# A change to a kernel

A Trainium2 kernel in raw Bass. Each change is traced through the code before it is run; then its result is given, and at the end why.

## The inputs

From the reference program:

~~~python
kernel_name = 'mk_recurrent_d1_jaxref_r4_b4a310'
~~~

The reference program's inputs, by name, type and shape:

~~~text
L0_attn_x: float32 [8, 512, 512]
L0_attn_Wq: float32 [512, 512]
L0_attn_Wk: float32 [512, 512]
L0_attn_Wv: float32 [512, 512]
L0_attn_Wo: float32 [512, 512]
L0_ffn_w_fc: float32 [2048, 512]
L0_ffn_w_proj: float32 [512, 2048]
~~~

## The kernel

This version passes the check below. Parts that the changes do not touch are left out, as marked.

~~~python
import itertools
from contextlib import ExitStack
import concourse.bass as bass
from concourse import mybir
F32 = mybir.dt.float32
F16 = mybir.dt.float16
BF16 = mybir.dt.bfloat16
ALU = mybir.AluOpType
ACT = mybir.ActivationFunctionType
AX_X = mybir.AxisListType.X
P = 128
NB, S, D = 8, 512, 512
H, DK = 16, 32
NF = DK // 2
F = 4 * D
NT = S // P
ND = D // P
FC = F // P
HS = P // NF
GH = P // DK
NG = H // GH
KS = 3 * DK
SPLITS = 3
KM = KS + SPLITS
# ... lines 25 to 47 left out
OUT_BESIDE_SCORES = (NT - OUT_EARLY) * OUT_MATMULS
BIAS_DVE = 4
LN_STEPS = 9
# ... lines 51 to 57 stand in the diff
DW = D + 2
DOWN_BESIDE_SCORES = (NT - 1) * DOWN_MATMULS
EXP_COLS = [sum(n * ((i + 1) * P + 412) if i else 940 for i, _, n in ROUNDS[:r + 1]) for r in range(NR)]
# ... lines 61 to 73 left out
LAST_BANKS = (0, 1, 2, 3)
# ... lines 75 to 77 left out
def program(nc, x, w_q, w_k, w_v, w_o, w_fc, w_proj, rope_cos, rope_sin, out, norm_row):
    with ExitStack() as ctx:
        def sb(name, shape, dt):
            return ctx.enter_context(nc.sbuf_tensor(name, shape, dt))
        def sem(name):
            return ctx.enter_context(nc.semaphore(name))
        qkT = sb("qkT", [P, 2, 2, ND, 2, 2, P], F16)
        voT = sb("voT", [P, 2, 2, ND, D], F16)
        fcT = sb("fcT", [P, ND, F], F16)
        proj_ones = sb("proj_ones", [P, FC, DW], F16)
        projT = proj_ones[:, :, 1:D + 1]
# ... lines 89 to 92 left out
        arena_f = arena[:].rearrange("p a b c -> p (a b c)")
# ... lines 94 to 115 left out
        split_buf = sb("split_buf", [P, 2, 4, S], F16)
# ... lines 117 to 129 left out
        ident16 = sb("ident16", [P, P], F16)
        ident32 = sb("ident32", [P, P], F32)
# ... lines 132 to 136 left out
        ln = sb("ln", [P, 8, NT], F32)
# ... lines 138 to 141 left out
        w_part = ln[:].rearrange("p k t -> p (k t)")[:, 0:2 * N_ABS]
        w_all = sb("w_all", [P, 6], F32)
        scl = sb("scl", [P, 20], F32)
        raw_attn = [gate_f[:, 0:ND * D].rearrange("p (c d) -> p c d", c=ND), ctxT[:].rearrange("p a b t -> p (a b t)").bitcast(F32).rearrange("p (a t) -> p a t", a=ND),
# ... lines 146 to 153 stand in the diff
        banks = ctx.enter_context(nc.psum_tensor("banks", [P, 8, 512], F32))
        banks_f = banks[:].rearrange("p b c -> p (b c)")
        banks16 = banks[:].rearrange("p b c -> p (b c)").bitcast(F16).rearrange("p (b c) -> p b c", b=8)
        st_region = [banks[:, 0:3, :].rearrange("p b c -> p (b c)"), banks[:, 3:6, :].rearrange("p b c -> p (b c)")]
        w_dma = [sem(f"w_dma{i}") for i in range(6)]
        tab_dma, ones_dma = sem("tab_dma"), sem("ones_dma")
        consts = sem("consts")
# ... lines 161 to 168 stand in the diff
        last_x_dma, last_ready = sem("last_x_dma"), sem("last_ready")
        first_x_dma = [sem(f"first_x_dma{t}") for t in range(NT)]
        resid_dma = [sem("resid_dma0"), sem("resid_dma1")]
        stack_dma = [sem("stack_dma0"), sem("stack_dma1")]
        bn_ready, mv_ready, ln_step = sem("bn_ready"), sem("mv_ready"), sem("ln_step")
        xhat_ready, row_dma, rows_dma = sem("xhat_ready"), sem("row_dma"), sem("rows_dma")
        xT_ps, xhi_ready, xlo_ready = sem("xT_ps"), sem("xhi_ready"), sem("xlo_ready")
        rope_row_ready = sem("rope_row_ready")
        qk_ps, rope_prod_ready, rope_sum_ready = sem("qk_ps"), sem("rope_prod_ready"), sem("rope_sum_ready")
# ... lines 178 to 197 left out
        S_Q, S_K, S_V, S_O, INV, EXP_SCALE, SVO = 0, 1, 2, 3, 4, 8, 9
        G_FC, G_PROJ, INV_G, DIV, INV_DIV, BIT_EPS_G, HALF_GP, MINUS_LIFT = 10, 11, 12, 13, 15, 17, 18, 19
        def col(c):
            return scl[:, c:c + 1]
        units = [("attn", m, o) for m in (2, 0, 1) for o in range(ND)]
        n_first = len(units)
        units += [("fc", o) for o in range(0, FC, 2)]
        units += [("proj", o, f) for o in (0, 2, 1, 3) for f in range(0, 4, 2)]
        n_tern = len(units) - n_first
        units += [("attn", 3, o) for o in range(ND)]
# ... lines 208 to 231 stand in the diff
            if unit[0] == "fc":
                return raw_fc[:, unit[1]:unit[1] + 2, :].rearrange("p o d -> p (o d)")
            return raw_proj[:, unit[1], unit[2] * 512:(unit[2] + 2) * 512]
        block = ctx.enter_context(nc.Block())
        @block.sync
        def _(sp):
            def load_weight(raw, w, n):
                sp.dma_start(raw, w.rearrange("(c p) d -> p c d", p=P)).then_inc(w_dma[n], 16)
            for t in range(NT):
                sp.dma_start(x_sb[:, t, :], x[0].rearrange("(t p) d -> t p d", p=P)[t]).then_inc(first_x_dma[t], 16)
            load_weight(raw_attn[2], w_v, 2)
            load_weight(raw_attn[0], w_q, 0)
# ... lines 244 to 250 stand in the diff
                sp.dma_start(resid[:, t % 2, :], x[b].rearrange("(t p) d -> t p d", p=P)[t]).then_inc(resid_dma[t % 2], 16)
            def store_result(b):
                for t in range(NT):
                    sp.wait_ge(result_ready, b * NT + t + 1)
                    sp.dma_start(out[b].rearrange("(t p) d -> t p d", p=P)[t], result[:, t, :]).then_inc(out_dma, 16)
                    if t + 2 < NT:
                        load_resid(b, t + 2)
            def store_norms(b):
                sp.wait_ge(ln_ready, b + 1)
                for t in range(NT):
                    sp.dma_start(norm_row[t * P:(t + 1) * P], norm_c[:, t:t + 1]).then_inc(row_dma, 16)
            def spread_norms(b, first=False):
                sp.wait_ge(row_dma, b * NT * 16 + NT * 16)
                if not first:
                    sp.wait_ge(invT_ready, b)
                sp.dma_start(norm_rows, norm_row.partition_broadcast(P)).then_inc(rows_dma, 16)
            def body(b, first=False, last=False):
                if not first:
                    load_resid(b - 1, 0)
                    load_resid(b - 1, 1)
                    if b == 1:
                        sp.wait_ge(xT_ps, 2 * NT)
                        load_weight(raw_attn[3], w_o, 3)
                for pair in range(4):
                    stack, heads = (q_stack, k_stack)[pair // 2], slice(HS * (pair % 2), HS * (pair % 2 + 1))
# ... lines 276 to 282 stand in the diff
                    sp.wait_ge(rot_lo_ready, b * 8 + 2 * pair + 2)
                    order = ((0, 0, 1), (0, 1, 0))[pair // 2]
                    for third, part in enumerate(order):
                        for half in range(2):
                            row = third * DK + half * NF
                            sp.dma_start(stack[row:row + NF, heads, :], split_buf[:, pair % 2, 2 * part + half, :]
                                         ).then_inc(stack_dma[pair % 2], 16)
                def load_next():
                    sp.dma_start(x_sb, x[b + 1].rearrange("(t p) d -> p t d", p=P)).then_inc(x_dma, 16)
# ... lines 292 to 295 left out
                sp.wait_ge(maxT_ready, b + 1)
                sp.dma_start(q_stack[KS:KM, :, :], maxT[:, :]).then_inc(max_dma, 16)
                if not last:
# ... lines 299 to 304 stand in the diff
            for b in range(1, NB - 1):
                body(b)
            body(NB - 1, last=True)
            sp.wait_ge(sums_read, 2 * NB)
            sp.dma_start(xhat, x[NB - 1].rearrange("(t p) d -> p t d", p=P)).then_inc(last_x_dma, 16)
            for t in range(NT):
                if t == 0:
                    sp.wait_ge(result_ready, (NB - 1) * NT + 1)
                else:
                    sp.wait_ge(last_ready, t)
                sp.dma_start(out[NB - 1].rearrange("(t p) d -> t p d", p=P)[t], result[:, t, :]).then_inc(out_dma, 16)
            sp.wait_ge(out_dma, NB * NT * 16)
        @block.tensor
        def _(pe):
# ... lines 319 to 335 stand in the diff
                pe.matmul(banks[:, bank, 0:P], w_all[:, m:m + 1].broadcast_to([P, P]), ident32[:], start=True, stop=True).then_inc(w_max_all, 1)
            def add_magnitudes(m):
                pe.wait_ge(w_abs_ready, m + 1)
# ... lines 339 to 345 stand in the diff
            def three_products(out_ap, hi_lo, n, key):
                for c in range(n):
                    for k, (a, r) in enumerate(((0, 0), (0, 1), (1, 0))):
                        lhs, rhs = hi_lo(a, r, c)
                        mm = pe.matmul(out_ap, lhs, rhs, start=(c == 0 and k == 0), stop=(c == n - 1 and k == 2))
                return mm
# ... lines 352 to 358 left out
            def late_out_projection(b):
                for t in range(OUT_EARLY, NT):
                    if t >= 2:
                        pe.wait_ge(scaled_ready, b * NT + t - 1)
                    for c in range(NG):
                        for k, (a, r) in enumerate(((0, 0), (0, 1), (1, 0))):
                            mm = pe.matmul(banks[:, 7 - t % 2, :], ctxT[:, a, c, t * P:(t + 1) * P], voT[:, 1, r, c, :],
                                           start=(c == 0 and k == 0), stop=(c == NG - 1 and k == 2))
                            if c == NG - 1 and k == 2:
                                mm.then_inc(wo_ps, 1)
                            yield
            def turn_tokens(b, t, first=False):
                if t == 0 and not first:
# ... lines 372 to 378 stand in the diff
            def last_out_products(b, t, groups):
                for c in groups:
                    for k, (a, r) in enumerate(((0, 0), (0, 1), (1, 0))):
                        mm = pe.matmul(banks[:, LAST_BANKS[t], :], ctxT[:, a, c, t * P:(t + 1) * P], voT[:, 1, r, c, :],
                                       start=(c == 0 and k == 0), stop=(c == NG - 1 and k == 2))
                return mm
# ... lines 385 to 389 left out
                for t in range(NT):
                    last_out_products(b, t, range(NG - 1, NG)).then_inc(wo_ps, 1)
            def body(b, first=False, last=False):
# ... lines 393 to 415 stand in the diff
                                       ND, "qk").then_inc(qk_ps, 1)
                        for u in TURNS_AFTER_QK[2 * pair + half] if first else []:
                            turn_weights(u, u + 1)
                        if first and (pair, half) == (1, 0):
                            add_magnitudes(0)
# ... lines 421 to 427 stand in the diff
                    i, h0, n = ROUNDS[r]
                    if S_BANKS[r % NSB] in UP_BANKS and r < NSB:
                        pe.wait_ge(sq_ready, b * FC + UP_END[S_BANKS[r % NSB]])
                    if r == 0:
                        for s in stack_dma:
                            pe.wait_ge(s, (b + 1) * 192)
                        pe.wait_ge(rope_prod_ready, b * 16 + 16)
# ... lines 435 to 448 left out
                    pe.matmul(diagonal, ident16[:], mask, start=False, stop=True).then_inc(s_ps, 1)
                for f in range(FC):
                    if f < 2:
                        pe.wait_ge(v_ready, b * NT + 4 - f)
                    elif f < NUB:
                        pe.wait_ge(rope_prod_ready, b * 16 + 12)
# ... lines 455 to 461 stand in the diff
                                           start=(c == 0 and part == 0), stop=(c == ND - 1 and part == 1))
                    mm.then_inc(fc_ps, 1)
                    for u in TURNS_IN_UP.get(f, []) if first else []:
                        turn_weights(u, u + 1)
                    if first and f == 0:
                        add_magnitudes(1)
                    if FC - EARLY <= f < FC - 1:
                        score_round(f - (FC - EARLY))
                def down():
                    for h in range(N_HALF):
# ... lines 472 to 475 left out
                        if h == 0:
                            pe.wait_ge(sq_ready, b * FC + FC - 2)
# ... lines 478 to 485 left out
                        for f in range(FC):
                            if h == 0:
                                pe.wait_ge(hid_lo_ready, b * FC + f + 1)
                            for part in range(2):
                                mm = pe.matmul(banks[:, DOWN_BANKS[h % 3], 0:cols.stop - cols.start],
# ... lines 491 to 496 left out
                    for part in range(2):
                        for f in range(FC):
                            mm = pe.matmul(banks[:, 7, :], hid[:, part, f, S - P:S], projT[:, f, :],
# ... lines 500 to 520 left out
                for i in range(NT):
                    mm = pe.transpose(banks16[0:SPLITS * H, 1, i * P:(i + 1) * P],
# ... lines 523 to 529 left out
                for t in range(NT):
                    mm = pe.matmul(banks[:, 6, D // 2 + 2 + t:D // 2 + 3 + t], sq_sum[:, t * P:(t + 1) * P], ones32[:], start=True, stop=True)
# ... lines 532 to 537 left out
                def scores(h):
# ... lines 539 to 547 left out
                    for j in (0, 1, 3, 2):
                        at, n = KEY_COLS[j], S - j * P
                        mm = pe.matmul(ps[:, at:at + n], k_stack[0:KM, h, j * P:(j + 1) * P], q_stack[0:KM, h, j * P:S],
                                       start=True, stop=True)
                    mm.then_inc(st_ps, 1)
                def turn_inverses():
                    pe.wait_ge(inv_split, b + 1)
                    pe.wait_ge(centred, b * NT + 1)
                    for i in range(NT):
                        mm = pe.transpose(banks16[0:SPLITS * H, 6, i * P:(i + 1) * P],
                                          inv_parts[:, i].rearrange("p s h -> p (s h)"), ident16[:])
                    mm.then_inc(invT_ps, 1)
                def weigh(g, j):
# ... lines 561 to 575 left out
                    for k in range(GH):
                        head = GH * g + k
                        mm = pe.matmul(banks[k * DK:(k + 1) * DK, 6, j * P:S], v_sb[:, j, head * DK:(head + 1) * DK],
                                       probs[:, g % 2, k, at:at + n], start=(j == 0), stop=(j == NT - 1),
                                       tile_position=(0, k * DK))
                    if j == NT - 1:
                        mm.then_inc(pv_ps, 1)
                for g in range(NG + 1):
                    for k in range(GH):
# ... lines 585 to 597 left out
                        if g == NG and not last:
                            if k == 0:
                                for t in range(3):
                                    turn_tokens(b + 1, t)
                            if k == 1:
# ... lines 603 to 616 stand in the diff
            body(NB - 1, last=True)
            last_out_projection(NB - 1)
        @block.scalar
        def _(act):
            def keep_weights(u):
                unit = units[u]
                act.wait_ge(w_turned, u + 1)
                if unit[0] != "attn":
# ... lines 625 to 650 stand in the diff
                                     accum_out=w_part[:, N_ABS * m + k:N_ABS * m + k + 1]).then_inc(w_abs_part, 1)
# ... lines 652 to 681 stand in the diff
                        if half == 0 and pair >= 2:
                            act.wait_ge(stack_dma[pair % 2], b * 192 + 96)
                        if half == 0 and pair == 0 and not first:
                            act.wait_ge(ctx_lo, b * NG)
                        nc.scalar.copy(split_buf[:, pair % 2, half, :], rope_sum[:, pair % 2, half, :]).then_inc(rot_hi_ready, 1)
                for pair in range(3):
                    for k in PROJ_SUMS_BEFORE_ROPE[pair] if first else []:
                        sum_magnitudes(1, k)
                    for n, u in enumerate(KEPT_BEFORE_ROPE[pair] if first else []):
                        keep_weights(u)
                        if pair == 2 and n == 1:
                            for k in range(5, N_ABS):
                                sum_magnitudes(1, k)
                    for u in OUT_KEPT_BEFORE_ROPE[pair] if b == 1 else []:
                        keep_weights(u)
                    split_rotated(pair)
                nc.scalar.preload_act_table(ACT.Gelu)
# ... lines 699 to 705 stand in the diff
                    nc.scalar.activation(dst, banks[:, UP_BANKS[f % NUB], :], ACT.Square, scale=col(INV_G)).then_inc(sq_ready, 1)
                for f in range(FC):
                    act.wait_ge(fc_ps, b * FC + f + 1)
                    up = banks[:, UP_BANKS[f % NUB], :]
                    nc.scalar.activation(up, up, ACT.Gelu, scale=col(G_FC)).then_inc(gelu_ready, 1)
                    for u in KEPT_IN_UP.get(f, []) if first else []:
                        keep_weights(u)
# ... lines 713 to 718 left out
                if first:
                    act.wait_ge(rowsum_ps, 1)
                    nc.scalar.copy(w_rowsum[:], banks[:, 6, :]).then_inc(rowsum_kept, 1)
                for r, (i, h0, n) in enumerate(ROUNDS):
                    keys = (i + 1) * P
                    if r in SHORT:
                        act.wait_ge(shifted, b * len(SHORT) + SHORT.index(r) + 1)
                        block = banks[:, S_BANKS[r % NSB], 0:n * keys]
                        nc.scalar.activation(block, block, ACT.Exp, scale=col(EXP_SCALE)).then_inc(short_exp, 1)
                    else:
# ... lines 729 to 732 left out
                        for k in range(n):
                            block = banks[:, S_BANKS[r % NSB], k * keys:(k + 1) * keys]
                            mm = nc.scalar.activation(block, block, ACT.Exp, scale=col(EXP_SCALE),
                                                      bias=exp_bias[:, i, h0 + k:h0 + k + 1],
# ... lines 737 to 744 left out
                def split_context(g):
                    act.wait_ge(ctx_ready, b * NG + g + 1)
                    nc.scalar.copy(ctxT[:, 0, g, :], ctx_f32[:, g % 2, :]).then_inc(ctx_hi, 1)
                for h in range(H):
# ... lines 749 to 754 left out
                    nc.scalar.activation(probs[:, g % 2, h % GH, :], st_region[h % 2][:, 0:PROBS], ACT.Exp,
                                         scale=col(EXP_SCALE)).then_inc(probs_ready, 1)
# ... lines 757 to 761 left out
                for t in range(NT):
                    act.wait_ge(centred, b * NT + NT)
                    nc.scalar.activation(tanh_sb[:, t, :], gate[:, t, :], ACT.Tanh,
                                         scale=gate_scale[:, 0, t:t + 1]).then_inc(tanh_ready, 1)
                split_context(3)
            body(0, first=True)
            for b in range(1, NB - 1):
                body(b)
            body(NB - 1, last=True)
        @block.vector
        def _(dve):
            def largest(m):
                dve.wait_ge(w_dma[m], 16)
                nc.vector.tensor_reduce(w_all[:, m:m + 1], raw_attn[m].rearrange("p c d -> p (c d)"), AX_X, ALU.max,
                                        apply_absolute_value=True).then_inc(w_max_ready, 1)
# ... lines 777 to 790 stand in the diff
                    dve.wait_ge(w_abs_dve, N_ABS - ABS_ACT)
                nc.vector.tensor_reduce(w_all[:, 4 + m:5 + m], w_part[:, N_ABS * m:N_ABS * (m + 1)], AX_X, ALU.add).then_inc(w_abs_ready, 1)
            def ffn_scales(m):
# ... lines 794 to 800 left out
                if m == 0:
                    step(3, nc.vector.reciprocal(col(INV_G), gamma))
                    step(4, nc.vector.scalar_tensor_tensor(col(BIT_EPS_G), col(INV_G), BIT_EPS, col(INV_G), ALU.mult, ALU.mult))
                else:
                    step(3, nc.vector.tensor_scalar(col(HALF_GP), gamma, 0.5, None, ALU.mult))
                nc.vector.reciprocal(col(INV_DIV + m), col(DIV + m)).then_inc(divisors, 1)
# ... lines 807 to 813 stand in the diff
            def scale_of(k, m, bank, floor):
                at = 3 * k + (k == 3)
                dve.wait_ge(w_max_all, k + 1)
                attn_step(at + 1, nc.vector.tensor_reduce(col(m), banks[:, bank, 0:P], AX_X, ALU.max))
                attn_step(at + 2, nc.vector.tensor_scalar(col(m), col(m), floor, None, ALU.max))
                attn_step(at + 3, nc.vector.reciprocal(col(INV + m), col(m)))
            def out_weights():
                largest(3)
                scale_of(3, 3, 6, 1e-30)
# ... lines 823 to 830 stand in the diff
                                        AX_X, ALU.add, apply_absolute_value=True).then_inc(w_abs_dve, 1)
            def first_weights():
# ... lines 833 to 865 stand in the diff
                    dve.wait_ge(first_x_dma[t], 16)
                elif t == 0:
# ... lines 868 to 877 left out
            def split_parts(parts, value, factor, ready, count, done):
# ... lines 879 to 884 left out
                nc.vector.tensor_tensor(parts[:, :, 2, :], part_rest[:], parts[:, :, 1, :], ALU.subtract).then_inc(done, 1)
            def scale_by_gate(b, sums, tiles, final=False):
# ... lines 887 to 889 left out
                for t in tiles:
                    dve.wait_ge(wo_ps, b * NT + t + 1)
                    nc.vector.scalar_tensor_tensor(result[:, t, :], banks[:, LAST_BANKS[t] if final else 7 - t % 2, :],
                                                   gate_scale[:, 1, t:t + 1], gate[:, t, :], ALU.mult, ALU.mult).then_inc(scaled_ready, 1)
                    if final and t:
# ... lines 895 to 903 stand in the diff
                for t in tiles:
                    dve.wait_ge(xhi_ready, b * NT + t + 1)
                    tile = xT[:, :, :, t * P:(t + 1) * P]
                    nc.vector.tensor_tensor(tile[:, 1], banks[:, X_BANKS[t], :].rearrange("p (c n) -> p c n", c=ND), tile[:, 0],
                                            ALU.subtract).then_inc(xlo_ready, 1)
            def rope_rows(b):
                dve.wait_ge(rows_dma, b * 16 + 16)
                for k in (1, 0):
                    nc.vector.tensor_tensor(rope_row[:, k, :], norm_rows, rope_tab[:, k, :], ALU.mult).then_inc(rope_row_ready, 1)
            def body(b, first=False, last=False):
# ... lines 914 to 916 left out
                for pair in range(4):
# ... lines 918 to 922 left out
                    for k, (half, table) in enumerate(((0, 0), (1, 1), (0, 1), (1, 0))):
                        nc.vector.tensor_tensor(rope_prods[:, k, :], banks[:, 2 + 2 * (pair % 2) + half, :], rope_row[:, table, :],
                                                ALU.mult).then_inc(rope_prod_ready, 1)
                    if pair >= 2:
                        dve.wait_ge(rot_lo_ready, b * 8 + 2 * (pair - 2) + 2)
                    dve.wait_ge(rope_prod_ready, b * 16 + 4 * pair + 4)
                    for half, op in enumerate((ALU.subtract, ALU.add)):
                        nc.vector.tensor_tensor(rope_sum[:, pair % 2, half, :], rope_prods[:, 2 * half, :], rope_prods[:, 2 * half + 1, :],
# ... lines 931 to 933 left out
                    if pair == 3 and first:
                        total_magnitudes(1)
# ... lines 936 to 941 stand in the diff
                    i, h0, n = ROUNDS[r]
                    return banks[:, S_BANKS[r % NSB], 0:n * (i + 1) * P].rearrange("p (h k) -> p h k", h=n)
                def maxima(r):
# ... lines 945 to 947 left out
                    if 1 <= r <= BIAS_DVE:
                        bi, bh, bn_ = ROUNDS[r - 1]
                        dve.wait_ge(max_ready, b * NR + r)
                        nc.vector.tensor_scalar(exp_bias[:, bi, bh:bh + bn_], row_max[:, bi, bh:bh + bn_], col(EXP_SCALE), -1.0,
                                                ALU.mult, ALU.mult).then_inc(exp_bias_dve, 1)
                    if r in SHORT:
                        dve.wait_ge(max_ready, b * NR + r + 1)
                        nc.vector.tensor_tensor(scores_of(r), scores_of(r),
                                                row_max[:, i, h0:h0 + n].unsqueeze(2).broadcast_to([P, n, P]),
                                                ALU.subtract).then_inc(shifted, 1)
                    if r - SUM_LAG in SHORT:
                        i, h0, n = ROUNDS[r - SUM_LAG]
                        dve.wait_ge(short_exp, b * len(SHORT) + SHORT.index(r - SUM_LAG) + 1)
# ... lines 961 to 967 stand in the diff
                    dve.wait_ge(hid_hi_ready, b * FC + f + 1)
                    nc.vector.scalar_tensor_tensor(hid[:, 1, f, :], up, col(INV_G), hid[:, 0, f, :],
                                                   ALU.mult, ALU.subtract).then_inc(hid_lo_ready, 1)
                    for u in MADE_AFTER_UP.get(f, []) if first else []:
                        round_weights(u)
                    if f >= FC - EARLY:
# ... lines 974 to 985 left out
                nc.vector.tensor_copy(maxT[:, :], banks16[0:SPLITS * H, 1, 0:S]).then_inc(maxT_ready, 1)
# ... lines 987 to 992 left out
                nc.vector.tensor_scalar(sums[:, 0:2], gate_sum[:, 0:2, 0], 1.0 / F, None, ALU.mult).then_inc(sums_read, 1)
# ... lines 994 to 1058 left out
        def _(pool):
# ... lines 1060 to 1107 left out
            def normalise(b, first=False):
                for _ in normalise_steps(b, first):
                    pass
# ... lines 1111 to 1182 left out
def kernel(**inputs):
# ... lines 1184 to 1191 left out
    for name, a in named:
        arrays[f"in_{name}_dram"] = a
        args.append(nc.dram_tensor(f"in_{name}_dram", a.shape, _mybir.dt.from_np(a.dtype), kind="ExternalInput").ap())
    args.append(nc.dram_tensor("out_0_dram", (NB, S, D), F32, kind="ExternalOutput").ap())
    args.append(nc.dram_tensor("norm_row", (S,), F32, kind="Internal").ap())
# ... lines 1197 to 1199 left out
~~~

## The check

Each version is built for the chip and then run in the instruction-level simulator with its race detector on. The run must end, and the outputs must be finite and agree with the reference within bounds. A version can fail by a data race, a semaphore race, a deadlock, NaN or inf, wrong values, a read of memory that it has not written, or a refusal by the build. The simulator fills memory that was never written with NaN and refuses most reads of bytes that still belong to an earlier tile.

## Change 1, to the kernel above

~~~diff
--- before.py
+++ after.py
@@ -51,7 +51,7 @@
 LN_EARLY = 6
 IN_BANK_1 = LONG.index(max(r for r in range(NR) if S_BANKS[r % NSB] == 1)) + 1
 N_ABS = 8
-ABS_ACT = 3
+ABS_ACT = 6
 DOWN_MATMULS = 2 * FC
 DOWN_BANKS = (7, 5, 6)
 N_HALF = 2 * (NT - 1)
@@ -146,8 +146,6 @@
                     v_sb[:], xhat]
         raw_fc = stacks[:].rearrange("p a h t -> p (a h t)").bitcast(F32).rearrange("p (c d) -> p c d", c=FC)
         raw_proj = arena_f[:, 0:8192].rearrange("p (c d) -> p c d", c=ND)
-        rings = [split_buf[:].rearrange("p a (b s) t -> p (a b) s t", s=2),
-                 arena_f[:, 0:2048].bitcast(F16).rearrange("p (b s t) -> p b s t", b=4, s=2)]
         rounded = [gate_f[:, 0:NT * D].rearrange("p (s c) -> p s c", s=2),
                    ctxT[:].rearrange("p a b t -> p (a b t)").bitcast(F32).rearrange("p (s c) -> p s c", s=2)]
         magnitudes = resid[:].rearrange("p a t -> p (a t)")
@@ -161,8 +159,10 @@
         w_max_ready, w_max_all = sem("w_max_ready"), sem("w_max_all")
         w_abs_part, w_abs_dve, w_abs_ready, w_abs_all = sem("w_abs_part"), sem("w_abs_dve"), sem("w_abs_ready"), sem("w_abs_all")
         attn_scl_step, ffn_scl_step = sem("attn_scl_step"), sem("ffn_scl_step")
-        w_hi_ready, w_unit_ready = sem("w_hi_ready"), sem("w_unit_ready")
-        w_turned, w_kept = sem("w_turned"), sem("w_kept")
+        fc_dma = [sem("fc_dma0"), sem("fc_dma1")]
+        attn_hi, attn_kept = sem("attn_hi"), sem("attn_kept")
+        w_unit_ready, w_turned, tern_kept = sem("w_unit_ready"), sem("w_turned"), sem("tern_kept")
+        first_xhat = sem("first_xhat")
         divisors = sem("divisors")
         rowsum_ps, rowsum_kept = sem("rowsum_ps"), sem("rowsum_kept")
         x_dma, out_dma, max_dma = sem("x_dma"), sem("out_dma"), sem("max_dma")
@@ -208,24 +208,35 @@
         n_units = len(units)
         fu = [n_first + k for k in range(n_tern)]
         ou = [n_first + n_tern + k for k in range(ND)]
-        TURNS_AFTER_V = [[4], [5], [6], [7]]
-        TURNS_AFTER_QK = [[8, 9], [10, 11], [], [], fu[0:2], fu[2:3], fu[3:4], fu[4:5]]
+        TURNS_AFTER_V = [[4], [5], [6], [7, 8]]
+        FC_SUMS_AFTER_V = [(), (0,), (1,), (2,)]
+        TURNS_AFTER_QK = [[9, 10], [11], [], [], fu[0:2], fu[2:3], fu[3:4], fu[4:5]]
         TURNS_IN_UP = {0: fu[5:7], 1: fu[7:8], 2: fu[8:10], 3: fu[10:11], 4: fu[11:12], 6: fu[12:13], 7: fu[13:14], 8: fu[14:15], 9: fu[15:16]}
         MADE_AFTER_ROPE = [fu[0:2], fu[2:5], fu[5:8], fu[8:12]]
         MADE_AFTER_UP = {3: fu[12:13], 4: fu[13:14], 5: fu[14:15], 6: fu[15:16]}
-        PROJ_SUMS_BEFORE_ROPE = [(), (0, 1, 2), (3, 4), ()]
+        PROJ_SUMS_BEFORE_ROPE = [(), (0, 1), (2, 3, 4), ()]
         KEPT_BEFORE_ROPE = [[], fu[0:2], fu[2:5], []]
         KEPT_IN_UP = {0: fu[5:7], 1: fu[7:8], 2: fu[8:10], 3: fu[10:11], 4: fu[11:12], 6: fu[12:13], 7: fu[13:14], 8: fu[14:15], 9: fu[15:16]}
         OUT_TURNS_AFTER_QK = [[], ou[0:1], ou[1:2], ou[2:3], ou[3:4], [], [], []]
         OUT_KEPT_BEFORE_ROPE = [ou[0:1], ou[1:3], ou[3:4], []]
         def turn_bank(u):
-            if u < 3:
-                return (6, 7, 5)[u]
+            if u < ND:
+                return (6, 7, 5, 4)[u]
             if n_first <= u < n_first + n_tern:
                 return 6 if u % 2 == n_first % 2 else 0 if u < n_first + 4 else 3
-            return 6 + (u + 1) % 2
-        def ring(u):
-            return rings[u >= n_first][:, u % 4]
+            return 6 + u % 2
+        def attn_order(u):
+            return u if u < n_first else u - n_tern
+        def kept_parts(u, part):
+            _, m, o = units[u]
+            src = banks[:, turn_bank(u), :].rearrange("p (c n) -> p c n", c=ND)
+            if m >= 2:
+                return [(voT[:, m - 2, part, :, o * P:(o + 1) * P], src)]
+            pairs = []
+            for half in range(2):
+                dst = qkT[:, m, part, :, o // 2, half, :].rearrange("p c (f h) -> p c f h", h=HS)[:, :, :, GH * (o % 2):GH * (o % 2) + GH]
+                pairs.append((dst, src.rearrange("p c (h f two) -> p c f h two", h=GH, two=2)[:, :, :, :, half]))
+            return pairs
         def rounded_unit(u):
             return rounded[u // 2 % 2][:, u % 2, :]
         def raw_part(unit):
@@ -244,7 +255,10 @@
             load_weight(raw_attn[1], w_k, 1)
             sp.dma_start(rope_tab[:, 0, :], rope_cos).then_inc(tab_dma, 16)
             sp.dma_start(rope_tab[:, 1, :], rope_sin).then_inc(tab_dma, 16)
-            load_weight(raw_fc, w_fc, 4)
+            def load_fc(half):
+                chunks = slice(half * FC // 2, (half + 1) * FC // 2)
+                sp.dma_start(raw_fc[:, chunks, :], w_fc.rearrange("(c p) d -> p c d", p=P)[:, chunks, :]).then_inc(fc_dma[half], 16)
+            load_fc(0)
             def load_resid(b, t):
                 if t >= 2:
                     sp.wait_ge(result_ready, b * NT + t - 1)
@@ -276,7 +290,7 @@
                     if pair == 0 and not first:
                         sp.wait_ge(st_ps, b * H)
                     if pair % 2 == 0 and first:
-                        sp.wait_ge(w_unit_ready, n_first + FC // 4 * (1 + pair // 2))
+                        sp.wait_ge(w_unit_ready, FC // 4 * (1 + pair // 2))
                     if pair == 2 and first:
                         for row in range(KS, KM):
                             sp.dma_start(k_stack[row:row + 1, :, :], ones16[0:H * S // P, :]).then_inc(ones_dma, 16)
@@ -299,6 +313,7 @@
                     store_norms(b + 1)
                     spread_norms(b + 1)
             store_norms(0)
+            load_fc(1)
             spread_norms(0, first=True)
             load_weight(raw_proj, w_proj, 5)
             body(0, first=True)
@@ -319,17 +334,28 @@
             pe.wait_ge(consts, 1)
             def turn_weights(first, end):
                 for u in range(first, end):
-                    pe.wait_ge(w_unit_ready, u + 1)
-                    if u >= 3:
-                        pe.wait_ge(w_kept, u - 2 if u < 5 else u if u == n_first else u - 1)
-                    if u == n_first + 5:
-                        pe.wait_ge(rope_prod_ready, 16)
-                    for k in range(8 if n_first <= u < n_first + n_tern else 0):
-                        mm = pe.transpose(banks[:, turn_bank(u) + k // 4, (k % 4) * P:(k % 4 + 1) * P],
-                                          rounded_unit(u)[:, k * P:(k + 1) * P], ident32[:])
-                    for k in range(8 if u < n_first or u >= n_first + n_tern else 0):
-                        mm = pe.transpose(banks16[:, turn_bank(u), k * P:(k + 1) * P],
-                                          ring(u)[:, k // 4, (k % 4) * P:(k % 4 + 1) * P], ident16[:])
+                    if n_first <= u < n_first + n_tern:
+                        n = u - n_first
+                        pe.wait_ge(w_unit_ready, n + 1)
+                        if n < 2:
+                            pe.wait_ge(attn_kept, n_first)
+                        else:
+                            pe.wait_ge(tern_kept, n - 1)
+                        if n == 5:
+                            pe.wait_ge(rope_prod_ready, 16)
+                        for k in range(8):
+                            mm = pe.transpose(banks[:, turn_bank(u) + k // 4, (k % 4) * P:(k % 4 + 1) * P],
+                                              rounded_unit(u)[:, k * P:(k + 1) * P], ident32[:])
+                    else:
+                        _, m, o = units[u]
+                        if o == 0:
+                            pe.wait_ge(w_dma[m], 16)
+                        if n_first + n_tern <= u < n_first + n_tern + 2:
+                            pe.wait_ge(tern_kept, n_tern)
+                        elif u >= ND:
+                            pe.wait_ge(attn_kept, attn_order(u) - 1 if u > ND + 1 else u - ND + 1)
+                        for c in range(ND):
+                            mm = pe.transpose(banks[:, turn_bank(u), c * P:(c + 1) * P], raw_attn[m][:, o, c * P:(c + 1) * P], ident32[:])
                     mm.then_inc(w_turned, 1)
             def spread_largest(k, m, bank):
                 pe.wait_ge(w_max_ready, k + 1)
@@ -339,7 +365,7 @@
                 pe.matmul(banks[:, 5 * m, 0:1], ones32[:].broadcast_to([P, P]), w_all[:, 4 + m:5 + m], start=True, stop=True
                           ).then_inc(w_abs_all, 1)
             def ternary_row_sums():
-                pe.wait_ge(w_kept, n_first + n_tern)
+                pe.wait_ge(tern_kept, n_tern)
                 for f in range(FC):
                     mm = pe.matmul(banks[:, 6, :], ones16[:], projT[:, f, :], start=(f == 0), stop=(f == FC - 1))
                 mm.then_inc(rowsum_ps, 1)
@@ -372,7 +398,12 @@
                     pe.wait_ge(probs_ready, b * H - 1)
                 if t == 3 and not first:
                     pe.wait_ge(probs_ready, b * H)
-                pe.wait_ge(xhat_ready, b * NT + t + 1)
+                if t == 3 and first:
+                    pe.wait_ge(attn_scl_step, 1)
+                if first and t >= 2:
+                    pe.wait_ge(first_xhat, t - 1)
+                else:
+                    pe.wait_ge(xhat_ready, b * NT + t + 1 if first else b * NT + t - 1)
                 for c in range(ND):
                     mm = pe.transpose(banks[:, X_BANKS[t], c * P:(c + 1) * P], xhat[:, t, c * P:(c + 1) * P], ident32[:])
                 mm.then_inc(xT_ps, 1)
@@ -393,23 +424,27 @@
                 for t in range(NT):
                     pe.wait_ge(xlo_ready, b * NT + t + 1)
                     if t == 0 and first:
-                        pe.wait_ge(w_kept, ND)
+                        pe.wait_ge(attn_kept, ND)
                     if t >= 2:
                         pe.wait_ge(v_ready, b * NT + t - 1)
                     three_products(banks[:, t % 2, :],
                                    lambda a, r, c: (xT[:, a, c, t * P:(t + 1) * P], voT[:, 0, r, c, :]),
                                    ND, "v").then_inc(v_ps, 1)
+                    if first and t == 0:
+                        spread_largest(1, 0, 4)
+                    if first and t == 3:
+                        spread_largest(2, 1, 5)
                     for u in TURNS_AFTER_V[t] if first else []:
                         turn_weights(u, u + 1)
-                    if first and t == 2:
-                        spread_largest(2, 1, 5)
                 if b == 1:
                     spread_largest(3, 3, 6)
                 for pair in range(4):
                     if pair >= 2:
                         pe.wait_ge(rope_prod_ready, b * 16 + 4 * (pair - 2) + 4)
                     if first:
-                        pe.wait_ge(w_kept, ND + 2 * pair + 2)
+                        pe.wait_ge(attn_kept, ND + 2 * pair + 2)
+                    if first and pair == 1:
+                        pe.wait_ge(attn_scl_step, 7)
                     for half in range(2):
                         three_products(banks[:, 2 + 2 * (pair % 2) + half, :],
                                        lambda a, r, c: (qkT[:, pair // 2, r, c, pair % 2, half, :], xT[:, a, c, :]),
@@ -421,7 +456,7 @@
                         for u in OUT_TURNS_AFTER_QK[2 * pair + half] if b == 1 else []:
                             turn_weights(u, u + 1)
                 if b == 1:
-                    pe.wait_ge(w_kept, n_units)
+                    pe.wait_ge(attn_kept, n_units - n_tern)
                 if not first:
                     out_projection(b - 1)
                 def score_round(r):
@@ -455,7 +490,7 @@
                     else:
                         pe.wait_ge(sq_ready, b * FC + f - NUB + 1)
                     if first:
-                        pe.wait_ge(w_kept, n_first + max(f // 2 + 1, 4))
+                        pe.wait_ge(tern_kept, max(f // 2 + 1, 4))
                     for c in range(ND):
                         for part in range(2):
                             mm = pe.matmul(banks[:, UP_BANKS[f % NUB], :], fcT[:, c, f * P:(f + 1) * P], xT[:, part, c, :],
@@ -603,14 +638,10 @@
                                 turn_tokens(b + 1, 3)
                     if g > 0:
                         weigh(g - 1, NT - 1)
-            spread_largest(0, 2, 1)
-            turn_weights(0, 2)
-            for t in range(2):
+            turn_weights(0, ND)
+            spread_largest(0, 2, 3)
+            for t in range(NT):
                 turn_tokens(0, t, first=True)
-            for t in range(2, NT):
-                turn_weights(t, t + 1)
-                turn_tokens(0, t, first=True)
-            spread_largest(1, 0, 4)
             body(0, first=True)
             for b in range(1, NB - 1):
                 body(b)
@@ -625,26 +656,25 @@
                     lifted = banks[:, turn_bank(u):turn_bank(u) + 2, :].rearrange("p b c -> p (b c)")
                 if unit[0] == "fc":
                     dst = fcT[:, :, unit[1] * P:(unit[1] + 2) * P].rearrange("p c (o n) -> p o c n", o=2)
-                    mm = nc.scalar.activation(dst, lifted.rearrange("p (o c n) -> p o c n", o=2, c=ND), ACT.Sign, bias=col(MINUS_LIFT))
+                    nc.scalar.activation(dst, lifted.rearrange("p (o c n) -> p o c n", o=2, c=ND), ACT.Sign, bias=col(MINUS_LIFT)
+                                         ).then_inc(tern_kept, 1)
                 elif unit[0] == "proj":
                     _, o, f = unit
-                    mm = nc.scalar.activation(projT[:, 4 * f:4 * f + 8, o * P:(o + 1) * P], lifted.rearrange("p (f n) -> p f n", f=8),
-                                              ACT.Sign, bias=col(MINUS_LIFT))
+                    nc.scalar.activation(projT[:, 4 * f:4 * f + 8, o * P:(o + 1) * P], lifted.rearrange("p (f n) -> p f n", f=8),
+                                         ACT.Sign, bias=col(MINUS_LIFT)).then_inc(tern_kept, 1)
                 else:
                     _, m, o = unit
-                    src = banks16[:, turn_bank(u), :].rearrange("p (s c n) -> p s c n", s=2, c=ND)
-                    if m >= 2:
-                        mm = nc.scalar.copy(voT[:, m - 2, :, :, o * P:(o + 1) * P], src)
-                    for part, half in [(p, h) for p in range(2) for h in range(2)] if m < 2 else []:
-                        part_src = src[:, part].rearrange("p c (h f two) -> p c f h two", h=GH, two=2)[:, :, :, :, half]
-                        dst = qkT[:, m, part, :, o // 2, half, :].rearrange("p c (f h) -> p c f h", h=HS)
-                        mm = nc.scalar.copy(dst[:, :, :, GH * (o % 2):GH * (o % 2) + GH], part_src)
-                mm.then_inc(w_kept, 1)
+                    act.wait_ge(attn_scl_step, {2: 3, 0: 6, 1: 9, 3: 13}[m])
+                    for dst, src in kept_parts(u, 0):
+                        mm = nc.scalar.activation(dst, src, ACT.Copy, scale=col(INV + m))
+                    mm.then_inc(attn_hi, 1)
             def sum_magnitudes(m, k):
                 raw = (raw_fc, raw_proj)[m].rearrange("p c d -> p (c d)")
                 width = F * D // P // N_ABS
-                if k == 0:
-                    act.wait_ge(w_dma[4 + m], 16)
+                if m == 0 and k % 4 == 0:
+                    act.wait_ge(fc_dma[k // 4], 16)
+                if m == 1 and k == 0:
+                    act.wait_ge(w_dma[5], 16)
                 if m or k:
                     act.wait_ge(w_abs_part, ABS_ACT * m + k)
                 nc.scalar.activation(magnitudes, raw[:, k * width:(k + 1) * width], ACT.Abs,
@@ -652,30 +682,31 @@
             def normalise(b, t):
                 act.wait_ge(ln_ready, b + 1)
                 nc.scalar.activation(xhat[:, t, :], x_sb[:, t, :], ACT.Identity, scale=ln[:, 6, t:t + 1],
-                                     bias=ln[:, 7, t:t + 1]).then_inc(xhat_ready, 1)
+                                     bias=ln[:, 7, t:t + 1]).then_inc(first_xhat, 1)
             def split_tokens(b, tiles=range(NT)):
                 for t in tiles:
                     act.wait_ge(xT_ps, b * NT + t + 1)
                     nc.scalar.copy(xT[:, 0, :, t * P:(t + 1) * P],
                                    banks[:, X_BANKS[t], :].rearrange("p (c n) -> p c n", c=ND)).then_inc(xhi_ready, 1)
-            for t in range(NT):
+            for t in range(2, NT):
                 normalise(0, t)
-            for u in range(2):
+            for u in range(ND):
                 keep_weights(u)
-            split_tokens(0, (0,))
-            for u in range(2, ND):
-                keep_weights(u)
-            split_tokens(0, range(1, NT))
+            split_tokens(0)
             def body(b, first=False, last=False):
                 for t in range(NT):
                     act.wait_ge(v_ps, b * NT + t + 1)
                     nc.scalar.activation(v_sb[:, t, :], banks[:, t % 2, :], ACT.Copy, scale=norm_c[:, t:t + 1]).then_inc(v_ready, 1)
                     for u in TURNS_AFTER_V[t] if first else []:
                         keep_weights(u)
-                for u in range(2 * ND, 3 * ND) if first else []:
+                    for k in FC_SUMS_AFTER_V[t] if first else ():
+                        sum_magnitudes(0, k)
+                for u in range(9, n_first) if first else []:
                     keep_weights(u)
-                    if u < 2 * ND + ABS_ACT:
-                        sum_magnitudes(0, u - 2 * ND)
+                    if u >= 10:
+                        sum_magnitudes(0, u - 7)
+                if first:
+                    sum_magnitudes(0, 5)
                 def split_rotated(pair):
                     for half in range(2):
                         act.wait_ge(rope_sum_ready, b * 8 + 2 * pair + half + 1)
@@ -699,7 +730,7 @@
                 def square(f):
                     act.wait_ge(hid_lo_ready, b * FC + f + 1)
                     if b == 1 and f == 0:
-                        act.wait_ge(w_unit_ready, n_units)
+                        act.wait_ge(w_turned, n_units)
                     if f > NSQ:
                         act.wait_ge(sq_added, b * (FC - 1) + f - NSQ)
                     dst = sq_sum[:] if f == 0 else squares[f % NSQ]
@@ -777,14 +808,12 @@
             def attn_step(k, ins):
                 ins.then_inc(attn_scl_step, 1)
                 dve.wait_ge(attn_scl_step, k)
-            def split_weights(u):
+            def keep_low(u):
                 _, m, o = units[u]
-                if 4 <= u:
-                    dve.wait_ge(w_turned, u - 3)
-                nc.vector.tensor_scalar(ring(u)[:, 0, :], raw_attn[m][:, o, :], col(INV + m), None, ALU.mult).then_inc(w_hi_ready, 1)
-                dve.wait_ge(w_hi_ready, u + 1 if u < n_first else u + 1 - n_tern)
-                nc.vector.scalar_tensor_tensor(ring(u)[:, 1, :], raw_attn[m][:, o, :], col(INV + m), ring(u)[:, 0, :],
-                                               ALU.mult, ALU.subtract).then_inc(w_unit_ready, 1)
+                dve.wait_ge(attn_hi, attn_order(u) + 1)
+                for (dst, src), (high, _) in zip(kept_parts(u, 1), kept_parts(u, 0)):
+                    mm = nc.vector.scalar_tensor_tensor(dst, src, col(INV + m), high, ALU.mult, ALU.subtract)
+                mm.then_inc(attn_kept, 1)
             def total_magnitudes(m):
                 dve.wait_ge(w_abs_part, ABS_ACT + N_ABS * m)
                 if m == 0:
@@ -807,7 +836,9 @@
                 dve.wait_ge(divisors, m + 1)
             def round_weights(u):
                 k, m = u - n_first, int(units[u][0] == "proj")
-                if k >= 4:
+                if k < 4:
+                    dve.wait_ge(w_turned, n_first)
+                else:
                     dve.wait_ge(w_turned, u - 3)
                 nc.vector.tensor_scalar(rounded_unit(u), raw_part(units[u]), col(INV_DIV + m), LIFT,
                                         ALU.mult, ALU.add).then_inc(w_unit_ready, 1)
@@ -823,8 +854,6 @@
                 attn_step(14, nc.vector.tensor_tensor(col(SVO), col(S_V), col(S_O), ALU.mult))
                 nc.vector.tensor_scalar(gate_scale[:, 1, :], gate_scale[:, 0, :], col(SVO), None, ALU.mult).then_inc(ffn_step, 1)
                 dve.wait_ge(ffn_step, 7)
-                for u in ou:
-                    split_weights(u)
             def absolute_sum(k):
                 width = F * D // P // N_ABS
                 nc.vector.tensor_reduce(w_part[:, k:k + 1], raw_fc.rearrange("p c d -> p (c d)")[:, k * width:(k + 1) * width],
@@ -833,33 +862,32 @@
                 nc.vector.memset(col(MINUS_LIFT), -LIFT)
                 statistics(0)
                 largest(2)
-                scale_of(0, 2, 1, 1e-30)
+                normalise(0, range(2))
+                scale_of(0, 2, 3, 1e-30)
                 for u in range(ND):
-                    split_weights(u)
+                    keep_low(u)
+                split_tokens(0, (0, 1))
                 largest(0)
-                split_tokens(0, (0,))
+                split_tokens(0, (2,))
                 scale_of(1, 0, 4, 1e-12)
-                split_weights(ND)
-                split_tokens(0, (1, 2))
-                split_weights(ND + 1)
                 split_tokens(0, (3,))
-                for u in range(ND + 2, 2 * ND):
-                    split_weights(u)
+                keep_low(ND)
                 largest(1)
+                keep_low(ND + 1)
+                keep_low(ND + 2)
                 scale_of(2, 1, 5, 1e-12)
-                for u in range(2 * ND, 3 * ND - 2):
-                    split_weights(u)
-                dve.wait_ge(w_dma[4], 16)
-                for k in range(ABS_ACT, N_ABS - 2):
-                    absolute_sum(k)
-                for u in range(3 * ND - 2, 3 * ND):
-                    split_weights(u)
+                keep_low(ND + 3)
+                keep_low(ND + 4)
+                dve.wait_ge(tab_dma, 32)
+                rope_rows(0)
+                dve.wait_ge(fc_dma[1], 16)
+                keep_low(ND + 5)
+                absolute_sum(N_ABS - 2)
+                keep_low(ND + 6)
+                absolute_sum(N_ABS - 1)
+                keep_low(ND + 7)
                 attn_step(10, nc.vector.scalar_tensor_tensor(col(EXP_SCALE), col(S_Q), DK ** -0.5 / ROPE_SHRINK ** 2, col(S_K),
                                                              ALU.mult, ALU.mult))
-                dve.wait_ge(tab_dma, 32)
-                rope_rows(0)
-                for k in range(N_ABS - 2, N_ABS):
-                    absolute_sum(k)
                 total_magnitudes(0)
             def token_statistics(b, t):
                 if b == 0:
@@ -895,9 +923,9 @@
                         dve.wait_ge(last_x_dma, 16)
                         dve.wait_ge(scaled_ready, b * NT + t + 1)
                         nc.vector.tensor_tensor(result[:, t, :], result[:, t, :], xhat[:, t, :], ALU.add).then_inc(last_ready, 1)
-            def normalise(b):
+            def normalise(b, tiles=range(NT)):
                 dve.wait_ge(ln_ready, b + 1)
-                for t in range(NT):
+                for t in tiles:
                     nc.vector.tensor_scalar(xhat[:, t, :], x_sb[:, t, :], ln[:, 6, t:t + 1], ln[:, 7, t:t + 1],
                                             ALU.mult, ALU.add).then_inc(xhat_ready, 1)
             def split_tokens(b, tiles=range(NT)):
@@ -936,6 +964,8 @@
                         ffn_scales(1)
                     for u in MADE_AFTER_ROPE[pair] if first else []:
                         round_weights(u)
+                    for u in OUT_KEPT_BEFORE_ROPE[pair] if b == 1 else []:
+                        keep_low(u)
                 if not first:
                     scale_by_gate(b - 1, b * 8 + 8, range(OUT_EARLY))
                 def scores_of(r):
@@ -961,7 +991,7 @@
                         nc.vector.tensor_reduce(row_sum[:, i, h0:h0 + n], scores_of(r - SUM_LAG), AX_X, ALU.add).then_inc(short_summed, 1)
                 for f in range(FC):
                     if f % (FC // 2) == 0 and first:
-                        dve.wait_ge(w_unit_ready, n_first + n_tern - (0 if f else n_tern // 4))
+                        dve.wait_ge(w_unit_ready, n_tern - (0 if f else n_tern // 4))
                     dve.wait_ge(gelu_ready, b * FC + f + 1)
                     up = banks[:, UP_BANKS[f % NUB], :]
                     nc.vector.tensor_scalar(hid[:, 0, f, :], up, col(INV_G), None, ALU.mult).then_inc(hid_hi_ready, 1)
~~~

### Trace

1. Hunks in order.
   - `ABS_ACT` goes from 3 to 6.
   - `rings` is removed.
   - Semaphores `fc_dma[2]`, `attn_hi`, `attn_kept`, `tern_kept` and `first_xhat` appear; `w_hi_ready` and `w_kept` go.
   - The turn and sum tables and `turn_bank` change: banks 6, 7, 5, 4, then `6 + u % 2`. `attn_order` and `kept_parts` are new.
   - SP loads w_fc in two halves.
   - PE turns raw fp32 attention weights straight from `raw_attn`, with new waits. `turn_tokens` waits, `spread_largest` places and waits on `attn_scl_step` 1 and 7 change.
   - ACT writes the high part from PSUM with a scale, normalises tiles 2 and 3 only, and takes six fc sums.
   - DVE gets `keep_low`, reordered `first_weights`, `normalise(0, range(2))`, and loses `split_weights` in `out_weights`.

2. Counts. With F=2048 and FC=16, `n_first`=12, `n_tern`=16, `n_units`=32, so `ou`=28..31. `attn_order(28..31)`=12..15. `attn_kept` ends at 16 = `n_units - n_tern`, the value PE waits for in batch 1. `tern_kept` ends at 16. `w_unit_ready` now counts only ternary units, and the SP waits 4 and 8 and the DVE waits 12 and 16 follow that.

3. Do first-batch turns overwrite unread banks? u=4 goes to bank 6 (last u=0) and waits `attn_kept` 1. u=5 goes to bank 7 (last u=1) and waits 2. u=6 waits 5, which is unit 4 kept. u=11 waits 10, which is unit 9 kept. Each low part follows its high part by `attn_hi`, and `attn_kept` is raised by the later reader, so both readers have finished.

4. Can the first batch deadlock? PE: v t0 (`xlo_ready` 1), then `spread_largest(1, 0, 4)` needs `w_max_ready` 2. DVE reaches `largest(0)` after `split_tokens(0, (0, 1))`, which needs only ACT and PE token turns. Those need `attn_scl_step` 1 for t=3, raised by the first reduction of `scale_of(0, 2, 3)`. DVE's `scale_of(1)` then gets `w_max_all` 2. ACT keeps u=4 after `v_ready` 1 and step 6, and `keep_low(4)` follows. `scale_of(2)` comes after `keep_low(6)`; PE turns 6 after v t2 with `attn_kept` 5, then v t3 and `spread_largest(2, 1, 5)`. ACT keeps 7 and 8 after v t3, matching turns `[7, 8]`. Turns 9, 10 and 11 wait 8, 9 and 10, reached by keeps 7, 8 and 9. No cycle among the printed lines.

5. Maxima scratch banks, first batch. `spread_largest(0, 2, 3)` writes bank 3. Token turn t=3 carries the new wait on `attn_scl_step` 1, the increment of the reduction that reads it. Spreads 1 and 2 use banks 4 and 5, next overwritten by q/k pair 1, `banks[:, 2 + 2 * (pair % 2) + half, :]`. `if first and pair == 1: pe.wait_ge(attn_scl_step, 7)` names the reduction of `scale_of(2)` (at=6, step 7), which covers step 4 too. Bank 4 also held u=3, and `attn_kept >= ND` precedes the spread. These three are protected.

6. xhat counting. DVE raises `xhat_ready` to 2 in batch 0, and ACT raises `first_xhat` to 2. PE waits `b * NT + t - 1` later: b=1, t=0 gives 3, and t=3 gives 6 = 2+4. Any other user of `xhat_ready` would stand in left-out lines; nothing is rested on one.

7. fc sums. Width is 1024 of 8192, so chunks 0..3 are half 0 and 4..7 half 1; ACT waits `fc_dma[k // 4]` at k=0 and k=4. DVE takes 6 and 7 after `fc_dma[1]`. `w_abs_dve` 2 = 8-6, and `w_abs_part` 6 for m=0 and 14 for m=1 agree with `6 * m + k`.

8. Reuse of raw buffers. `rounded` overlays `raw_attn[0]` and `raw_attn[1]`. `round_weights` with k<4 now waits `w_turned >= 12`, so all PE reads are done, and DVE's own maxima reads were ordered through the scale steps. `v_sb` overlays `raw_attn[2]`; ACT writes it only after waiting for turns 0..3.

9. Batch 1, the output weights. `spread_largest(3, 3, 6)` writes `banks[:, 6, 0:P]` and raises `w_max_all` to 4. DVE `scale_of(3, 3, 6, 1e-30)` waits for that, then reads `banks[:, 6, 0:P]` in `tensor_reduce`, raising `attn_scl_step` to 11. What does PE do next in bank 6? Pair 0 runs halves 0 and 1 into banks 2 and 3 with no wait: the `attn_kept` and step-7 waits are under `first`, and the `rope_prod_ready` wait needs pair>=2. Then `OUT_TURNS_AFTER_QK[1]` = `ou[0:1]` calls `turn_weights(28, 29)`.

10. For u=28, `turn_bank` is 6 + 0 = 6, and its four transposes fill bank 6, columns 0:512, including 0:P. Its waits are `w_dma[3] >= 16` and `tern_kept >= 16`. `w_dma[3]` is the load that preceded `largest(3)`; `tern_kept` reached 16 in batch 0. Neither follows the reduction.

11. Did something removed order it? The old turn waited `w_unit_ready, u + 1` = 29, raised by `split_weights(28)`, which ran inside `out_weights` after `scale_of(3)` had read the bank. That edge is gone. Could another route replace it? `w_max_ready` 4 is before the reduction. `xlo_ready` and `v_ready` waits precede the spread. ACT's wait on step 13 comes before its copy, which itself waits for the turn, so it holds ACT and not PE. No printed wait on PE lies between the reduction and the transpose. PE's 24 products in between are time, not an order.

12. So DVE's read of bank 6 and PE's write of the same bytes, also the same bank and quadrants, are unordered. The Trainium skill's PSUM page says any two engines on one bank × quadrant must be semaphore-guarded, and that a TensorE write against a VectorE read is a collision.

13. Remaining places. u=29 goes to bank 7, waiting `tern_kept` 16. u=30 waits `attn_kept` 13 (u=28 kept) and u=31 waits 14. DVE keeps ou[1] after pair 1's rope, whose products PE has already issued, so no cycle. `keep_low` reads one PSUM input and one SBUF input, which is legal, and both engines write fp16 only in SBUF.

14. Weighing: the first batch's scratch banks each got a replacement wait, but bank 6 in batch 1 did not. The missing edge is independent of timing. Values would probably be right when DVE is prompt, so the forecast is a race reported on bank 6, in batch 1, between the maximum's reduction and the first output-weight transpose. The left-out lines of the Pool and SP are a smaller uncertainty.

Verdict before the run: it fails with a data race (chance of passing: 7 in 100).

### Result

The version was refused by the build.

~~~text
AssertionError: scalar_tensor_tensor: in0 lowers to [[4096, 128], [128, 4], [2, 16], [32, 4]], which has 3 free dimensions of more than one element; the compiler back end takes at most two besides the partition dimension (contiguous dimensions merge: slice or rearrange the operand so that they do, or issue one scalar_tensor_tensor per outer index) (the compiler back end: "ScalarTensorTensor instruction requires 2D or 3D inputs")
  line 802, in program: @block.vector
  line 1082, in _: first_weights()
  line 874, in first_weights: keep_low(ND)
  line 815, in keep_low: mm = nc.vector.scalar_tensor_tensor(dst, src, col(INV + m), high, ALU.mult, ALU.subtract)
~~~

## Trying a fix

The message names `keep_low(ND)`, the first query unit. In `kept_parts`, `m < 2` gives views of shape [128, ND, 16, 4]. The refused `in0` is the PSUM source: partition step 4096, then c with step 128 and count 4, f with step 2 and count 16, h with step 32 and count 4. The output and `high` also keep c, f and h apart, because c strides over the pair and half dimensions of `qkT`. So the new `keep_low` brought the fault; the value and output units have at most two free dimensions. One instruction per c leaves f and h only, and keeps the layout that ACT fills.

Step 10 also holds: unit 28 overwrites bank 6 with no wait on the reduction that raises `attn_scl_step` to 11. A wait for 11 before unit 28 replaces the removed edge.

~~~diff
--- before.py
+++ after.py
@@ -351,4 +351,6 @@
                         if o == 0:
                             pe.wait_ge(w_dma[m], 16)
+                        if u == n_first + n_tern:
+                            pe.wait_ge(attn_scl_step, 11)
                         if n_first + n_tern <= u < n_first + n_tern + 2:
                             pe.wait_ge(tern_kept, n_tern)
@@ -813,5 +815,6 @@
                 dve.wait_ge(attn_hi, attn_order(u) + 1)
                 for (dst, src), (high, _) in zip(kept_parts(u, 1), kept_parts(u, 0)):
-                    mm = nc.vector.scalar_tensor_tensor(dst, src, col(INV + m), high, ALU.mult, ALU.subtract)
+                    for c in range(ND) if m < 2 else [slice(None)]:
+                        mm = nc.vector.scalar_tensor_tensor(dst[:, c], src[:, c], col(INV + m), high[:, c], ALU.mult, ALU.subtract)
                 mm.then_inc(attn_kept, 1)
             def total_magnitudes(m):
~~~

Each query and key slice now has two free dimensions, and `attn_kept` still rises once a unit, on the last slice. Step 11 follows the maximum read from bank 6 and needs only the spread that PE has already issued, so the wait adds no cycle; it also orders unit 29 behind DVE's earlier work. The build stopped before any simulation, so a race hidden in left-out Pool lines or bank tables remains the main risk. A pass is more likely than not. Chance of passing: 70 in 100.

The patched version passed the check.

The run confirms that the build takes the operands with `c` fixed, and the check passes (the patched version was not run on a chip). The patch cures the refusal and keeps the change, at eight low-part instructions per query or key unit in place of two. The wait for 11 was not tested alone, so it is not proven. The run ended, so the wait brings no deadlock; which DVE work it puts ahead of unit 29 rests on the left-out call of `out_weights`. In the output and `high`, the stride of `c` keeps only `c` apart: `f` and `h` stay apart because the slice takes `GH` = 4 of each run of `HS` = 8.

## Why change 1 failed

The rule is the back end's, as the message gives it: a `scalar_tensor_tensor` operand may keep at most two free dimensions of more than one element after merging. Before the change the interleaved query and key views went to `nc.scalar.copy`. `split_weights` gave its `scalar_tensor_tensor` only plain rows, `ring(u)[:, 0, :]` and `raw_attn[m][:, o, :]`, with one free dimension each.

On a chip. The build refuses this version, so no program exists and nothing reaches a chip.

The trace in hindsight. Step 13 went wrong: "`keep_low` reads one PSUM input and one SBUF input, which is legal". It checked memories and assumed the shape. `kept_parts` was listed in step 1, yet its views for `m < 2` were never expanded. The move from a ScalarE copy to a VectorE `scalar_tensor_tensor` was the place to count.

Steps 9 to 12 named a second fault: u = 28 turns into bank 6 with no edge after the reduction of `scale_of(3, 3, 6, 1e-30)`. No run shows it, since the build stopped before any simulation and the patched version already carries the wait. Its number agrees with the code: `at` is 3 * 3 + 1 = 10, so the reduction is step 11. The ranking in step 14 failed because a refusal by the build comes before any race.

To carry over. For any `scalar_tensor_tensor` on strided views, as when a view moves to it from a ScalarE copy, write out step and count of every operand for each branch of the helper and count the free dimensions left after merging. Two is the limit the message gives.
